# A change to a kernel

A Trainium2 kernel in raw Bass. Each change is traced through the code before it is run; then its result is given, and at the end why.

## The inputs

From the reference program:

~~~python
kernel_name = 'mk_recurrent_d4_jaxref_r8_c0a422'
~~~

The reference program's inputs, by name, type and shape:

~~~text
L0_attn_hidden_states: float32 [2, 1024, 128]
L0_attn_w_q: float32 [32, 128]
L0_attn_w_k: float32 [32, 128]
L0_attn_w_v: float32 [32, 128]
L0_attn_w_o: float32 [128, 32]
L0_attn_gate: float32 [1]
L0_attn_memory: float32 [32, 32]
L0_attn_memory_norm: float32 [32]
L0_ffn_cond: float32 [4, 512, 64]
L0_ffn_mask: float32 [4, 512]
L0_ffn_W_shared: float32 [128, 128]
L0_ffn_W_expert: float32 [128, 128]
L0_ffn_W_gate: float32 [128, 7]
L0_ffn_bias: float32 [128]
L1_attn_W_in: float32 [128, 512]
L1_attn_b_in: float32 [512]
L1_attn_W_xp: float32 [256, 64]
L1_attn_b_xp: float32 [64]
L1_attn_W_dt: float32 [256, 128]
L1_attn_b_dt: float32 [128]
L1_attn_W_out: float32 [256, 128]
L1_attn_b_out: float32 [128]
L1_attn_A_log: float32 [64]
L1_attn_D: float32 [128]
L1_ffn_norm_weight: float32 [128]
L1_ffn_router_w: float32 [8, 128]
L1_ffn_sw1: float32 [128, 512]
L1_ffn_sb1: float32 [512]
L1_ffn_sw2: float32 [512, 128]
L1_ffn_sb2: float32 [128]
L1_ffn_ew1: float32 [8, 128, 512]
L1_ffn_eb1: float32 [8, 512]
L1_ffn_ew2: float32 [8, 512, 128]
L1_ffn_eb2: float32 [8, 128]
L2_attn_w_G: float32 [8, 4, 128]
L2_attn_b_G: float32 [8, 4]
L2_attn_w_K: float32 [8, 64, 128]
L2_attn_w_V: float32 [8, 64, 128]
L2_attn_w_Q: float32 [8, 64, 128]
L2_attn_w_O: float32 [512, 128]
L2_attn_init_K_rec: float32 [4, 32, 64]
L2_attn_init_V_rec: float32 [4, 32, 64]
L2_ffn_W_r: float32 [128, 128]
L2_ffn_W_k: float32 [128, 128]
L2_ffn_W_v: float32 [128, 128]
L2_ffn_mu_r: float32 [128]
L2_ffn_mu_k: float32 [128]
L3_attn_w_qkv: float32 [192, 128]
L3_attn_w_out: float32 [128, 64]
L3_attn_b_out: float32 [128]
L3_ffn_router_w: float32 [16, 128]
L3_ffn_router_bias: float32 [16]
L3_ffn_up_proj: float32 [16, 128, 64]
L3_ffn_gate_proj: float32 [16, 128, 64]
L3_ffn_down_proj: float32 [16, 64, 128]
L3_ffn_sh_gate: float32 [128, 128]
L3_ffn_sh_up: float32 [128, 128]
L3_ffn_sh_down: float32 [128, 128]
~~~

## The kernel

This version passes the check below. Parts that the changes do not touch are left out, as marked.

~~~python
from contextlib import ExitStack
import numpy as np
import concourse.bass as bass
from concourse import mybir
ALU = mybir.AluOpType
ACT = mybir.ActivationFunctionType
AX = mybir.AxisListType
F32 = mybir.dt.float32
BF16 = mybir.dt.bfloat16
U32 = mybir.dt.uint32
B, T, D = 2, 1024, 128
P = 128
GT = 512
G = T // GT
CT = 128
# ... lines 16 to 22 left out
ST = 64
E1, H1 = 8, 512
HJ = H1 // P
# ... lines 26 to 31 stand in the diff
VT_JOBS = [[range(0, 8), range(8, 16), range(16, 17)], [range(17, 25), range(25, 33)]]
ROUTE3_STEPS = [{6: 1, 7: 1, 9: 2, 10: 3}, {0: 3, 1: 4}]
NORM0, VAR0 = {0: 0, 3: 1}, {5: 0, 6: 1}
LAG = 0
HID_UNDER = 4096
ROOM = 24200
PACK0 = [("wqk", 2 * DM), ("wkvg", KVG), ("wsh", D), ("wex", D), ("bias", 1), ("mnorm", DM),
         ("gate", 1)]
SMALL0 = [("mem", DM + 1), ("wo", D)]
PACK1 = [("win", 512), ("wdt", 2 * D), ("wxp", 2 * ST), ("wout", 2 * D), ("rw", E1), ("sw1", H1), ("sw2", HJ * D)]
BIAS1 = [("bin", 4), ("bdt", 1), ("bout", 1), ("dskip", 1), ("wn", 1), ("sb1", HJ), ("sb2", 1), ("eb1", E1 * HJ)]
SMALL1 = [("alog", 1), ("bxp", 1)]
PACK2 = [("wg", 32), ("wkv", NH * 128), ("wq", NH * DK), ("wo", 4 * D), ("init", NE * L),
# ... lines 45 to 66 stand in the diff
    return (np.concatenate([c[n].astype(np.float32) for n, _ in CONST], 1),
            np.concatenate([b[n].astype(mybir.dt.np(BF16)) for n, _ in CONSTB], 1))
def columns(pack):
    at, out = 0, {}
# ... lines 71 to 76 left out
        self.sem, self.count, self.reached = sem, 0, reached
    def step(self, *milestone, by=1):
        self.count += by
        if milestone:
            self.reached[milestone] = (self.sem.name, self.count)
        return self.sem, by
def four_layers(nc, known, x_in, cf, cb, p0, s0, p1, b1, s1, eb2, ew1, ew2, p2, bg, p3, wout3, out):
    reached = {}
    with ExitStack() as ctx:
        def sb(name, shape, dt=F32):
            return ctx.enter_context(nc.sbuf_tensor(name, shape, dt))
        sems = {}
        def sem(name):
            sems[name] = ctx.enter_context(nc.semaphore(name))
            return sems[name]
        def at(*milestone):
            name, value = known.get(milestone, ("next_x", 16))
            return sems[name], value
        def packed(tile, pack):
            where, _ = columns(pack)
# ... lines 97 to 114 left out
        K, KB = packed(const, CONST), packed(constb, CONSTB)
        ident = K["ident"]
        center = K["center"]
        mean = K["mean"]
        ones = K["ones"][0:ST]
        causal = K["causal"]
# ... lines 121 to 128 stand in the diff
        flag = sb("flag", [P, 4])
        half0 = sb("half0", [P, 1])
# ... lines 131 to 144 left out
        used, ends = [0], []
        def take(shape, parts=P, dt=F32):
            n = int(np.prod(shape))
            words = n if dt == F32 or dt == U32 else (n + 1) // 2
            v = room[0:parts, used[0]:used[0] + words]
            used[0] += words
            ends.append(used[0])
            if dt != F32:
                v = v.bitcast(dt)
            names = "abcd"[:len(shape)]
            if len(shape) == 1:
                return v
            return v.rearrange(f"p ({' '.join(names)}) -> p {' '.join(names)}", **dict(zip(names, shape)))
        used[0] = 0
# ... lines 159 to 182 left out
        L1_END = used[0]
# ... lines 184 to 202 left out
        used[0] = 0
        abc = take([NE, GB, L + 1])
        spare_a = used[0]
# ... lines 206 to 222 stand in the diff
        xs = take([3, GT])
        spare_d = used[0]
        yt = take([4, GT])
        xk = take([GT])
        of = xk
        used[0] = 0
# ... lines 229 to 239 left out
        used[0] = L1_END
# ... lines 241 to 244 left out
        used[0] = spare_b
# ... lines 246 to 250 left out
        used[0] = spare_a
        p3b = take([2, T])
        pt3 = take([2, C, P])
        ot3 = take([2, C, DK])
# ... lines 255 to 261 stand in the diff
        once_p = Steps(sem("once_tensor"), reached)
        once_v, once_a = Steps(sem("once_vector"), reached), Steps(sem("once_scalar"), reached)
        prog = {(e, l): Steps(sem(f"l{l}_{e}"), reached) for l in range(4)
                for e in ("tensor", "vector", "scalar", "gpsimd")}
        def gs(g):
            return slice(g * GT, (g + 1) * GT)
        def cs(c):
            return slice(c * CT, (c + 1) * CT)
        with nc.Block() as block:
            @block.sync
            def _(sp):
                xv = x_in.rearrange("b p t -> (b p) t")
                for name, pieces in (
# ... lines 275 to 279 left out
                    for dst, src in pieces:
                        sp.dma_start(dst, src).then_inc(ready[name], 16)
                sp.wait_ge(ready["first"], 16 * 5)
            @block.tensor
            def _(pe):
                pe.wait_ge(ready["input"], 16 * 2)
                for g in range(G):
                    nc.tensor.matmul(bank[g][:], center[:], x0[:, gs(g)], start=True, stop=True).then_inc(
                        *once_p.step("first xc", g))
                for g in range(G):
                    pe.wait_ge(*at("first sq", g))
                    nc.tensor.matmul(bank[G + g][:], mean[:], sq[:, g], start=True, stop=True).then_inc(
                        *once_p.step("first var", g))
            @block.gpsimd
            def _(pool):
# ... lines 295 to 300 left out
            def _(dve):
# ... lines 302 to 311 left out
                nc.vector.tensor_scalar(half0[:], W0["bias"], 0.5, None, ALU.mult).then_inc(*v.step())
# ... lines 313 to 341 left out
        with nc.Fori(0, B) as b:
            with nc.Block(no_gpsimd_drain=True) as block:
                rings = {"quick": [0, 1, 2, 3], "slow": [4, 5, 6, 7]}
                turn = {"quick": 0, "slow": 0}
                owner = {}
# ... lines 347 to 355 left out
                def _(sp):
# ... lines 357 to 366 left out
                def _(pe):
                    now = [0]
                    growing = set()
                    def step(*m):
                        growing.discard(m)
                        return prog["tensor", now[0]].step(*m)
                    def fresh(ring, *job):
                        while True:
                            i = rings[ring][turn[ring] % 4]
                            turn[ring] += 1
                            if owner.get(i) not in growing:
# ... lines 378 to 388 stand in the diff
                        pe.wait_ge(*at("x", l, g) if l else (next_x, 16))
                        src = x if l else x0
                        mm(fresh("slow", "xc", l, g)[:], center[:], src[:, gs(g)]).then_inc(*step("xc", l, g))
                    def variance(l, g):
                        pe.wait_ge(*at("sq", l, g))
                        mm(fresh("quick", "var", l, g)[:], mean[:], sq[:, g]).then_inc(*step("var", l, g))
# ... lines 395 to 539 left out
                    def layer2_rec(g):
# ... lines 541 to 548 left out
                        def spread(n):
                            he = n % NH * NE + n // NH
                            mm(fresh("quick", "gb", g, n)[:], sel_he[:, he:he + 1].to_broadcast([96, P]), g3[:]).then_inc(
                                *step("gb", g, n))
                        def project(n):
                            e, h = n // NH, n % NH
                            if h == 0:
                                accs[e] = fresh("slow", "gkv", g, e)
                            pe.wait_ge(*at("xs", g, n))
                            i = mm(accs[e][:], W2["wkv"][:, h * 128:(h + 1) * 128], xs[:, n % 3], start=h == 0,
                                   stop=h == NH - 1)
                            i.then_inc(*step("gkv", g, n))
# ... lines 561 to 571 left out
                    def layer2_att(g):
                        pe.wait_ge(*at("xk", g))
                        mm(fresh("quick", "r2", g)[:], W2["wr"], xr[:]).then_inc(*step("r2", g))
                        mm(fresh("quick", "k2", g)[:], W2["wk"], xk[:]).then_inc(*step("k2", g))
                        for n, blocks in enumerate(VT_JOBS[g]):
                            o = fresh("quick", "vt", g, n)
                            pe.wait_ge(*at("rec", g, NE - 1))
                            for k, blk in enumerate(blocks):
                                src = rec[64:128, blk, 1:L + 1].rearrange("p c e -> p (c e)")
# ... lines 581 to 645 stand in the diff
                            pe.wait_ge(ready["three"], 32)
                        pe.wait_ge(*at("xn", 3, g))
                        o = fresh("quick", "rt3", g)
                        for c in range(C):
                            i = mm(o[:, c * E3:(c + 1) * E3], xg[:, cs(c)], W3["rw"])
                        i.then_inc(*step("rt3", g))
                        yield
                        mm(fresh("quick", "qk3", g)[:], W3["wqk"], xg).then_inc(*step("qk3", g))
# ... lines 654 to 658 left out
                    def layer3(g):
                        xg = xn[3][:, gs(g)]
                        def score(c):
                            n = g * C + c
                            halves = (n + 4) // 4
                            pe.wait_ge(*at("k3", g))
                            for k in range(halves):
                                keys = min(GT, (n + 1) * CT - k * GT)
                                o = fresh("quick", "s3", n, k)
                                last = k == halves - 1
                                i = mm(o[:, 0:keys], q3[:, n * CT:(n + 1) * CT], k3[:, k * GT:k * GT + keys],
                                       stop=not last)
                                if last:
                                    i = mm(o[:, keys - CT:keys], identb[:], above[:], start=False)
                                i.then_inc(*step("s3", n, k))
                        def turned(c):
                            n = g * C + c
                            for k in range((n + 4) // 4):
                                o = fresh("quick", "pt3", n, k)
                                pe.wait_ge(*at("e3", n, k))
                                for j in range(min(4, n + 1 - 4 * k)):
                                    i = nc.tensor.transpose(o[:, cs(j)], p3b[:, n % 2, k * GT + j * CT:
                                                                             k * GT + (j + 1) * CT], ident[:])
                                i.then_inc(*step("pt3", n, k))
# ... lines 683 to 764 left out
                def psum(*job):
                    return bank[known.get(job + ("bank",), 0)]
                @block.scalar
                def _(act):
                    now = [0]
                    def step(*m):
                        return prog["scalar", now[0]].step(*m)
                    def after(*needs):
                        s = prog["scalar", now[0]]
                        if not s.count and now[0]:
                            s = prog["scalar", now[0] - 1]
                        if s.count:
                            act.wait_ge(s.sem, s.count)
                        for m in needs:
                            act.wait_ge(*at(*m))
                    def fn(o, i, f, bias=0.0, scale=1.0, **kw):
                        return nc.scalar.activation(o, i, f, bias=bias, scale=scale, **kw)
# ... lines 782 to 834 left out
                    def layer1(g):
                        def relus(e):
                            for j in range(1, HJ, 2):
# ... lines 838 to 843 left out
                                bias = W1["sb1"][:, j:j + 1] if e == E1 else W1["eb1"][:, e * HJ + j:e * HJ + j + 1]
# ... lines 845 to 850 left out
                        for j in range(4):
                            after(("xr", g, j), *([("tx1", g, j - 2)] if j >= 2 else [("tx1", 0, j + 2)] if g else []))
                            fn(tx[:, j % 2], psum("xr", g, j)[:], ACT.Tanh, scale=0.5,
                               bias=half1[:, j:j + 1]).then_inc(*step("tx", g, j))
# ... lines 855 to 858 left out
                        fn(dab[:], dab[:], ACT.Exp, scale=-1.0).then_inc(*step())
                        after()
                        fn(dab[:], dab[:], ACT.Ln, bias=1.0).then_inc(*step("dab", g))
                        after(("bx", g))
                        fn(bx[:, gs(g)], psum("bx", g)[0:ST], ACT.Identity, bias=S1["bxp"]).then_inc(
                            *step("bx", g, "read"))
                        fn(xd[:], xn[1][:, gs(g)], ACT.Identity, bias=W1["bout"], scale=W1["dskip"]).then_inc(
# ... lines 866 to 870 left out
                        fn(decay[:, gs(g)], psum("md", g)[0:ST], ACT.Exp, scale=neg_a[:]).then_inc(
# ... lines 872 to 876 left out
                        fn(ssum[:], psum("ss", g)[:], ACT.Copy).then_inc(*step("ssum", g))
                        reached[("ss", g, "read")] = reached[("ssum", g)]
                        after(("cbt", g))
                        fn(cbt1[:, g], psum("cbt", g)[0:E1], ACT.Copy).then_inc(*step("cbt_s", g))
# ... lines 881 to 886 left out
                    def gates(g):
                        after(("gt", g), *([("g3", 0)] if g else []))
                        fn(gfm[:, 0], psum("gt", g)[0:32], ACT.Exp, scale=-1.0, bias=neg_bg[:]).then_inc(
                            *step("gt", g, "read"))
                    def layer2_rec(g):
# ... lines 892 to 901 stand in the diff
                            fn(abc[:, e, :, 1:L + 1],
                               psum("ga", g, e)[:].rearrange("p (l c) -> p l c", c=L), ACT.Relu, scale=-1.0,
                               bias=1.0).then_inc(*step("abc", g, e))
                            reached[("ga", g, e, "read")] = reached[("abc", g, e)]
                        def summed(e):
                            after(("gkv", g, e * NH + NH - 1))
                            if e == 0 and g == 0:
                                act.wait_ge(*at("chains"))
                            fn(rec[:, 1 + g * GB:1 + (g + 1) * GB, 1:L + 1, e],
# ... lines 911 to 927 stand in the diff
                        after(("k2", g))
                        fn(kr[:], psum("k2", g)[:], ACT.Relu).then_inc(*step("k2", g, "read"))
# ... lines 930 to 974 stand in the diff
                        fn(k3[:, gs(g)], psum("qk3", g)[DK:P], ACT.Copy).then_inc(*step("k3", g))
# ... lines 976 to 978 left out
                        fn(v3[:, g * C:(g + 1) * C], psum("v3", g)[:, 0:C * DK].rearrange(
                            "p (c k) -> p c k", k=DK), ACT.Copy).then_inc(*step("v3_s", g))
                        reached[("v3", g, "read")] = reached[("v3_s", g)]
                        after(("gdiff3", g))
                        fn(w3s[:, g * C:(g + 1) * C, 1], w3s[:, g * C:(g + 1) * C, 0], ACT.Exp).then_inc(
                            *step("gexp3", g))
                    def layer3(g):
                        def probs(c):
                            n = g * C + c
                            halves = (n + 4) // 4
                            needs = [("mx3", n)]
                            if n >= 2:
                                needs.append(("pt3", n - 2, (n + 2) // 4 - 1))
                            after(*needs)
                            for k in range(halves):
                                keys = min(GT, (n + 1) * CT - k * GT)
                                fn(p3b[:, n % 2, k * GT:k * GT + keys], psum("s3", n, k)[:, 0:keys], ACT.Exp,
                                   bias=sm3[:, n, 0:1], accum_out=sm3[:, n, 1 + k:2 + k]).then_inc(
                                    *step("e3", n, k))
                                reached[("s3", n, k, "read")] = reached[("e3", n, k)]
                        def turned(c):
                            n = g * C + c
                            halves = (n + 4) // 4
                            for k in range(halves):
                                kc = min(4, n + 1 - 4 * k)
                                after(("pt3", n, k), *([("pv3", n - 1, (n + 3) // 4 - 1)] if n else []))
                                fn(pt3[:, k, 0:kc], psum("pt3", n, k)[:, 0:kc * CT].rearrange(
                                    "p (a b) -> p a b", b=CT), ACT.Copy).then_inc(*step("pt3_s", n, k))
# ... lines 1007 to 1013 stand in the diff
                                k = units[i]
                                needs = [("gate3", g, k)]
                                if i >= 2:
                                    needs.append(("hg3", g, units[i - 2]))
                                elif g:
                                    needs.append(("hg3", 0, EP3 - 1))
                                after(*needs)
                                fn(tg3[:, i % 2], psum("gate3", g, k)[:], ACT.Tanh, scale=0.5).then_inc(
                                    *step("tg3", g, k))
                            if i == 2:
                                after(("ct3", g))
                                fn(ct3[:, g], psum("ct3", g)[0:48].bitcast(BF16)[:, 0:GT], ACT.Copy).then_inc(
# ... lines 1026 to 1043 left out
                            if i == len(units):
                                after(("ob3", g))
                                fn(o3[:, g], psum("ob3", g)[0:DK], ACT.Copy).then_inc(*step("o3_s", g))
# ... lines 1047 to 1062 left out
                def _(dve):
                    now = [0]
                    v = nc.vector
                    def step(*m):
                        return prog["vector", now[0]].step(*m)
                    def after(*needs):
                        s = prog["vector", now[0]]
                        if not s.count and now[0]:
                            s = prog["vector", now[0] - 1]
                        if s.count:
                            dve.wait_ge(s.sem, s.count)
                        for m in needs:
                            dve.wait_ge(*at(*m))
# ... lines 1076 to 1342 left out
                    def layer2_rec(g):
                        side = shift(g)
                        for n in range(NE * NH):
# ... lines 1346 to 1360 left out
                            if n % NH == NH - 1 and n // NH >= 1:
                                scan(g, n // NH - 1)
                        scan(g, NE - 1)
                    def scan(g, e):
                        after(("gkv_s", g, e), ("abc", g, e))
                        r = rec[:, 1 + g * GB:1 + (g + 1) * GB].rearrange("p l c e -> p (l c) e")[:, :, e]
# ... lines 1367 to 1407 stand in the diff
                        after(("rt3", g))
                        v.tensor_tensor(lg3[:, cc], psum("rt3", g)[:, 0:C * E3].rearrange("p (c k) -> p c k", k=E3),
                                        W3["rb"].rearrange("p (a k) -> p a k", a=1).to_broadcast([P, C, E3]),
                                        ALU.add).then_inc(*step("rt3", g, "read"))
                        yield
                        top2(g, lg3, top3, idx3, idf3, E3)
# ... lines 1414 to 1420 left out
                        v.reciprocal(w3s[:, cc, 2], w3s[:, cc, 0]).then_inc(*step())
# ... lines 1422 to 1447 left out
                    def layer3(g):
                        def maxima(c):
                            n = g * C + c
                            halves = (n + 4) // 4
                            for k in range(halves):
                                keys = min(GT, (n + 1) * CT - k * GT)
                                after(("s3", n, k))
                                i = v.tensor_reduce(sm3[:, n, (3 if halves == 2 else 0) + k:][:, 0:1],
                                                    psum("s3", n, k)[:, 0:keys], AX.X, ALU.max, negate=True)
                                i.then_inc(*step(*(("mx3", n) if halves == 1 else ())))
                            if halves == 2:
                                after()
                                v.tensor_tensor(sm3[:, n, 0:1], sm3[:, n, 3:4], sm3[:, n, 4:5], ALU.min).then_inc(
                                    *step("mx3", n))
# ... lines 1462 to 1533 left out
                def _(pool):
                    now = [1]
                    def step(*m):
                        return prog["gpsimd", now[0]].step(*m)
                    for g in range(G):
# ... lines 1539 to 1550 left out
                        nc.gpsimd.tensor_tensor(xi[:, 1, gs(g)], xi[:, 1, gs(g)], sr[:, 1], ALU.mult).then_inc(
                            *step("z", g))
# ... lines 1553 to 1563 stand in the diff
                    nc.sync.sem_clear(s)
            nc.all_engine_barrier()
    return reached
def kernel(**inputs):
# ... lines 1568 to 1572 left out
    def col(v, p=P):
# ... lines 1574 to 1577 left out
        return np.concatenate(pieces, axis=1)
# ... lines 1579 to 1611 left out
    def build(known):
        nc = bacc.Bacc("TRN2", target_bir_lowering=False, num_devices=1)
        args = [nc.dram_tensor(k, v.shape, mybir.dt.from_np(v.dtype), kind="ExternalInput").ap() for k, v in given.items()]
        args.append(nc.dram_tensor("out_x", (B, P, T), F32, kind="ExternalOutput").ap())
        return nc, four_layers(nc, known, *args)
    _, known = build({})
    nc, _ = build(known)
    r = run(nc, [given], core_ids=[0])
    return np.ascontiguousarray(r.results[0]["out_x"].transpose(0, 2, 1))
~~~

## The check

Each version is built for the chip and then run in the instruction-level simulator with its race detector on. The run must end, and the outputs must be finite and agree with the reference within bounds. A version can fail by a data race, a semaphore race, a deadlock, NaN or inf, wrong values, a read of memory that it has not written, or a refusal by the build. The simulator fills memory that was never written with NaN and refuses most reads of bytes that still belong to an earlier tile.

## Change 1, to the kernel above

~~~diff
--- before.py
+++ after.py
@@ -26,6 +26,7 @@
 NH, NE, L, DK = 8, 4, 32, 64
 NB = T // L
 GB = GT // L
+MB = GB // 2
 E3, H3 = 16, 64
 EP3 = E3 // 2
 NEG = -1e30
@@ -45,22 +46,20 @@
          ("wr", D), ("wk", D), ("wv", D), ("mur", 1), ("muk", 1)]
 PACK3 = [("wqk", 2 * DK), ("wv", DK), ("bout", 1), ("rw", E3), ("rb", E3), ("gate", E3 * H3), ("up", E3 * H3),
          ("down", EP3 * D), ("shg", D), ("shu", D), ("shd", D)]
-CONST = [("ident", P), ("center", P), ("mean", P), ("causal", P), ("ones", P), ("iota", E3)]
-CONSTB = [("ident", P), ("above", P), ("sel_q", P), ("cage", NE * 2 * L), ("sel_p", EP3 * P), ("sel_e", NE),
-          ("sel_he", NH * NE)]
+CONST = [("ident", P), ("center", P), ("mean", P), ("causal", P), ("ones", P), ("iota", E3), ("older", L * NE),
+         ("older_t", L), ("newer_t", L)]
+CONSTB = [("ident", P), ("above", P), ("sel_p", EP3 * P), ("sel_e", NE), ("sel_he", NH * NE)]
 def constants():
     k = np.arange(P)
     eye = np.eye(P, dtype=np.float32)
     c = dict(ident=eye, center=eye - np.float32(1 / D), mean=np.full((P, P), 1 / D, np.float32),
              causal=(k[:, None] <= k[None]).astype(np.float32), ones=np.ones((P, P), np.float32),
              iota=np.repeat(np.arange(E3, dtype=np.float32)[None], P, 0))
-    q, key = np.arange(L), np.arange(2 * L)
-    cage = np.zeros((P, 2 * L), np.float32)
-    cage[:L] = np.where((key[None] > q[:, None]) & (key[None] <= q[:, None] + L), 0, NEG)
+    c["older"] = (k[None] // NE > k[:, None] % L).astype(np.float32)
+    c["older_t"] = (k[:, None] // NE > np.arange(L)[None]).astype(np.float32)
+    c["newer_t"] = 1 - c["older_t"]
     col = np.arange(P)
     b = dict(ident=eye, above=np.where(k[None] > k[:, None], np.float32(NEG), np.float32(0)),
-             sel_q=(k[:, None] == col[None] % L).astype(np.float32),
-             cage=np.repeat(cage, NE, 1),
              sel_p=(k[:, None, None] % 16 == 2 * np.arange(EP3)[None, :, None] + col[None, None] // H3).reshape(P, -1),
              sel_e=k[:, None] % NE == np.arange(NE)[None],
              sel_he=k[:, None] % 32 == np.arange(32)[None])
@@ -121,8 +120,8 @@
         iota8 = K["iota"]
         identb = KB["ident"]
         above = KB["above"]
-        sel_q = KB["sel_q"][0:L]
-        cage = KB["cage"][0:L]
+        older = K["older"].bitcast(U32)
+        older_t, newer_t = K["older_t"], K["newer_t"]
         sel_p = KB["sel_p"][0:48].rearrange("p (a b) -> p a b", b=P)
         sel_e = KB["sel_e"][0:96]
         sel_he = KB["sel_he"][0:96]
@@ -206,17 +205,18 @@
         rec = take([NB + 1, L + 1, NE])
         vt = take([NB + 1, DK])
         spare_b = used[0]
-        qf = take([GB, NH, L], DK)
-        prob = take([4, 2, 4 * 2 * L])
-        pt = take([3, GT])
-        smx = take([4, 6])
+        qf = take([GB, NH // 2, L])
+        krep = take([GB + 1, L * NE])
+        prob = take([3, 4, L * NE])
+        pt0 = take([2, 4, P])
+        pt1 = take([2, 4, P])
+        smx = take([4, 12])
         spare_c = used[0]
         dx = take([GT])
         xr = take([GT])
         kr = dx
         tr = take([GT])
-        assert used[0] <= L1_END
-        used[0] = L1_END
+        used[0] = max(used[0], L1_END)
         gfm = take([2, GT], 32)
         gb = take([2, GT], 32, BF16)
         g3 = take([GT], 96, BF16)
@@ -255,7 +255,8 @@
         o3 = take([2, GT], DK)
         assert used[0] <= spare_b, (used[0], spare_b)
         assert max(ends) <= ROOM, ends
-        bank = [ctx.enter_context(nc.psum_tensor(f"bank{i}", [P, GT], F32)) for i in range(8)]
+        banks = ctx.enter_context(nc.psum_tensor("bank", [P, 8, GT], F32))
+        bank = [banks[:, i] for i in range(8)]
         ready = {n: sem(f"loaded_{n}") for n in ("input", "first", "one", "experts", "two", "three")}
         next_x, stores = sem("next_x"), sem("stores")
         once = Steps(sem("once"), reached)
@@ -378,11 +379,24 @@
                                 break
                         if job[0] in ("ff", "s", "o3"):
                             growing.add(job)
-                        if i in owner:
-                            pe.wait_ge(*at(*owner[i], "read"))
+                        emptied(i)
                         owner[i] = job
                         reached[job + ("bank",)] = i
                         return bank[i]
+                    def emptied(i):
+                        if i in owner:
+                            pe.wait_ge(*at(*owner[i], "read"))
+                            if owner[i][0] == "pt":
+                                pe.wait_ge(*at(*owner[i], "copied"))
+                    def fresh_pair(*job):
+                        turn["quick"] += turn["quick"] % 2
+                        i = rings["quick"][turn["quick"] % 4]
+                        turn["quick"] += 2
+                        for k in (i, i + 1):
+                            emptied(k)
+                            owner[k] = job
+                        reached[job + ("bank",)] = i
+                        return bank[i], bank[i + 1]
                     def mm(o, lhsT, rhs, start=True, stop=True):
                         return nc.tensor.matmul(o, lhsT, rhs, start=start, stop=stop, skip_group_check=True)
                     def norm(l, g):
@@ -581,65 +595,67 @@
                                 i = nc.tensor.transpose(o[:, k * DK:(k + 1) * DK], src, ident[64:128, 64:128])
                             i.then_inc(*step("vt", g, n))
                         pv_bank = {}
-                        def score(l):
-                            lb = g * GB + l
-                            o = fresh("quick", "s2", g, l)
-                            mm(o[:].rearrange("p (a b) -> p a b", a=2), sel_q[:],
-                               cage[:].rearrange("p (a b) -> p a b", a=1).to_broadcast([L, 2, NE * 2 * L]), stop=False)
-                            if l == 0:
+                        def score(m):
+                            o = fresh_pair("s2", g, m)
+                            if m == 0:
                                 pe.wait_ge(*at("qf", g, 3))
-                            for hg in range(2):
-                                i = mm(o[:, hg * 256:hg * 256 + 256],
-                                       qf[:, l, 4 * hg:4 * hg + 4].rearrange("p h q -> p (h q)"),
-                                       rec[0:64, lb:lb + 2, 1:L + 1].rearrange("p b c e -> p b (c e)"),
-                                       start=False, stop=hg == 1)
-                            i.then_inc(*step("s2", g, l))
-                        def turned(l):
-                            o = fresh("quick", "pt", g, l)
-                            pe.wait_ge(*at("prob", g, l))
-                            for blk in range(2):
-                                for hg in range(2):
-                                    k = (blk * 2 + hg) * P
-                                    i = nc.tensor.transpose(o[:, k:k + P], prob[:, l % 4, hg, blk * P:(blk + 1) * P],
-                                                            ident[:])
-                            i.then_inc(*step("pt", g, l))
-                        def value(l):
-                            if l % 2 == 0:
-                                pv_bank[0] = fresh("slow", "pv", g, l // 2)
-                                if l == 0:
+                                pe.wait_ge(*at("krep", g, NE - 1))
+                            for li in range(2):
+                                l = 2 * m + li
+                                lb = g * GB + l
+                                mm(o[0][:, li * 256:li * 256 + 256], qf[0:64, l].rearrange("p j q -> p (j q)"),
+                                   rec[0:64, lb:lb + 2, 1:L + 1].rearrange("p b c e -> p b (c e)"))
+                                i = mm(o[1][:, li * 256:li * 256 + 256], qf[64:128, l].rearrange("p j q -> p (j q)"),
+                                       krep[64:128, l:l + 2].rearrange("p b k -> p (b k)"))
+                            i.then_inc(*step("s2", g, m))
+                        def turned(m):
+                            o = fresh("slow", "pt", g, m)
+                            pe.wait_ge(*at("prob", g, m))
+                            for k in range(4):
+                                i = nc.tensor.transpose(o[:, k * P:(k + 1) * P], prob[:, m % 3, k], ident[:])
+                            i.then_inc(*step("pt", g, m))
+                        def value(m):
+                            if m % 2 == 0:
+                                pv_bank[0] = fresh("slow", "pv", g, m // 2)
+                                if m == 0:
                                     pe.wait_ge(*at("vt_s", g, len(VT_JOBS[g]) - 1))
-                            o = pv_bank[0][0:DK, (l % 2) * 256:(l % 2) * 256 + 256]
-                            pe.wait_ge(*at("pt_s", g, l))
-                            for blk in range(2):
-                                i = mm(o, vt[:, g * GB + l + blk], pt[:, l % 3, blk * 256:(blk + 1) * 256],
-                                       start=blk == 0, stop=blk == 1)
-                            i.then_inc(*step("pv", g, l))
+                            pe.wait_ge(*at("pt0", g, m))
+                            pe.wait_ge(*at("pt1", g, m))
+                            for li in range(2):
+                                lb = g * GB + 2 * m + li
+                                cols = slice((m % 2) * 256 + li * P, (m % 2) * 256 + (li + 1) * P)
+                                for blk, keys in enumerate((pt0, pt1)):
+                                    for par in range(2):
+                                        i = mm(pv_bank[0][par * 64:par * 64 + 64, cols], vt[:, lb + blk],
+                                               keys[:, m % 2, par * 2 + li], start=blk == 0, stop=blk == 1)
+                            i.then_inc(*step("pv", g, m))
                         def project(half):
                             if half == 0:
                                 pv_bank[1] = fresh("slow", "s", 2, g)
                             t = slice(half * GT // 2, (half + 1) * GT // 2)
-                            pe.wait_ge(*at("yt", g, 4 * half + 3))
+                            pe.wait_ge(*at("yt", g, 2 * half + 1))
                             for j in range(4):
                                 i = mm(pv_bank[1][:, t], W2["wo"][:, cs(j)], yt[:, j, t], start=j == 0, stop=j == 3)
                             i.then_inc(*(step("s", 2, g) if half else step()))
                         entry = entry3(0)
-                        for l in range(GB + 7):
-                            if l == 2:
+                        for m in range(MB + 4):
+                            if m == 1:
                                 o = fresh("slow", "v2", g)
                                 pe.wait_ge(*at("kr", g))
                                 mm(o[:], W2["wv"], kr[:]).then_inc(*step("v2", g))
-                            if l == 6 and g == 0:
+                            if m == 3 and g == 0:
                                 gates(1)
-                            if l >= 6 and g == 1:
+                            if m >= 3 and g == 1:
                                 next(entry, None)
-                            if l < GB:
-                                score(l)
-                            if 3 <= l < GB + 3:
-                                turned(l - 3)
-                            if 5 <= l < GB + 5:
-                                value(l - 5)
-                            if l == 15 or l == GB + 6:
-                                project(l // 18)
+                            if m < MB:
+                                score(m)
+                            if 3 <= m < MB + 3:
+                                turned(m - 3)
+                            if 4 <= m:
+                                value(m - 4)
+                            if m == MB + 1:
+                                project(0)
+                        project(1)
                     def entry3(g):
                         xg = xn[3][:, gs(g)]
                         if g == 0:
@@ -892,10 +908,9 @@
                         if g == 0:
                             after(("x", 2, 1))
                         def query(j):
-                            after(("q2", g, j), *([("s2", 0, GB - 1)] if g else []))
-                            for half in range(2):
-                                fn(qf[:, :, 2 * j + half], psum("q2", g, j)[half * 64:half * 64 + 64].rearrange(
-                                    "p (l q) -> p l q", q=L), ACT.Copy, scale=DK ** -0.5).then_inc(*step("qf", g, j))
+                            after(("q2", g, j), *([("s2", 0, MB - 1)] if g else []))
+                            fn(qf[:, :, j], psum("q2", g, j)[:].rearrange("p (l q) -> p l q", q=L), ACT.Copy,
+                               scale=DK ** -0.5).then_inc(*step("qf", g, j))
                             reached[("q2", g, j, "read")] = reached[("qf", g, j)]
                         def decays(e):
                             after(("ga", g, e), *([("rec", 0, NE - 1)] if g else []))
@@ -911,17 +926,31 @@
                                psum("gkv", g, e)[:].rearrange("p (l c) -> p l c", c=L), ACT.Copy).then_inc(
                                 *step("gkv_s", g, e))
                             reached[("gkv", g, e, "read")] = reached[("gkv_s", g, e)]
+                        def again(e):
+                            after(("rec", g, e), *([("s2", 0, MB - 1)] if g else []))
+                            fn(krep[64:128, 1:GB + 1].rearrange("p b (c e) -> p b c e", e=NE)[:, :, :, e],
+                               rec[0:64, 1 + g * GB:1 + (g + 1) * GB, 1:L + 1, e], ACT.Copy).then_inc(
+                                *step("krep", g, e))
+                        def first_block():
+                            after(*([("s2", 0, MB - 1)] if g else []))
+                            fn(krep[64:128, 0].rearrange("p (c e) -> p c e", e=NE), rec[0:64, g * GB, 1:L + 1],
+                               ACT.Copy).then_inc(*step())
                         coming = (2, 1) if g == 0 else (3, 0)
                         for i in range(4):
                             decays(i)
                             if i == 3:
                                 summed(0)
                             query(i)
+                        first_block()
                         square(*coming)
                         summed(1)
                         rsqrt(*coming)
                         summed(2)
+                        again(0)
                         summed(3)
+                        again(1)
+                        again(2)
+                        again(3)
                     def layer2_att(g):
                         after(("r2", g))
                         fn(tr[:], psum("r2", g)[:], ACT.Tanh, scale=0.5).then_inc(*step("r2", g, "read"))
@@ -930,45 +959,48 @@
                         after()
                         fn(kr[:], kr[:], ACT.Square).then_inc(*step("kr", g))
                         for n, blocks in enumerate(VT_JOBS[g]):
-                            after(("vt", g, n), *([("pv", 0, GB - 1)] if g else []))
+                            after(("vt", g, n), *([("pv", 0, MB - 1)] if g else []))
                             k = len(blocks)
                             fn(vt[:, blocks[0]:blocks[0] + k], psum("vt", g, n)[:, 0:k * DK].rearrange(
                                 "p (a b) -> p a b", b=DK), ACT.Copy).then_inc(*step("vt_s", g, n))
                             reached[("vt", g, n, "read")] = reached[("vt_s", g, n)]
-                        def probs(l):
-                            needs = [("mx2", g, l)]
-                            if l >= 4:
-                                needs.append(("pt", g, l - 4))
+                        def probs(m):
+                            needs = [("mx2", g, m)]
+                            if m >= 3:
+                                needs.append(("pt", g, m - 3))
                             elif g == 1:
-                                needs.append(("pt", 0, GB - 1))
+                                needs.append(("pt", 0, MB - 1))
                             after(*needs)
-                            for hg in range(2):
-                                fn(prob[:, l % 4, hg], psum("s2", g, l)[:, hg * 256:hg * 256 + 256], ACT.Exp,
-                                   bias=smx[:, l % 4, hg:hg + 1],
-                                   accum_out=smx[:, l % 4, 2 + hg:3 + hg]).then_inc(*step("e2", g, l))
-                            reached[("s2", g, l, "read")] = reached[("e2", g, l)]
-                        def turned(l):
-                            needs = [("pt", g, l)]
-                            if l >= 3:
-                                needs.append(("pv", g, l - 3))
+                            i = known.get(("s2", g, m, "bank"), 0)
+                            for par in range(2):
+                                for li in range(2):
+                                    k = par * 2 + li
+                                    fn(prob[:, m % 3, k], bank[i + par][:, li * 256 + P:li * 256 + 2 * P], ACT.Exp,
+                                       bias=smx[:, m % 4, k:k + 1],
+                                       accum_out=smx[:, m % 4, 4 + k:5 + k]).then_inc(*step("e2", g, m))
+                            reached[("s2", g, m, "read")] = reached[("e2", g, m)]
+                        def turned(m):
+                            needs = [("pt", g, m)]
+                            if m >= 2:
+                                needs.append(("pv", g, m - 2))
                             elif g == 1:
-                                needs.append(("pv", 0, GB - 1))
+                                needs.append(("pv", 0, MB - 1))
                             after(*needs)
-                            fn(pt[:, l % 3], psum("pt", g, l)[:], ACT.Copy).then_inc(*step("pt_s", g, l))
-                            reached[("pt", g, l, "read")] = reached[("pt_s", g, l)]
+                            fn(pt0[:, m % 2], psum("pt", g, m)[:].rearrange("p (k q) -> p k q", q=P), ACT.Copy).then_inc(
+                                *step("pt", g, m, "copied"))
                         ahead = entry3(0)
-                        for l in range(GB + 3):
-                            if l == 6:
+                        for m in range(MB + 3):
+                            if m == 3:
                                 after(("of", g), *([("x", 3, 0)] if g else []))
                                 fn(tz[:], of[:], ACT.Tanh, scale=0.25).then_inc(*step("tz", 2, g))
-                            if l == 7 and g == 0:
+                            if m == 4 and g == 0:
                                 gates(1)
-                            if l >= 7 and g == 1:
+                            if m >= 4 and g == 1:
                                 next(ahead, None)
-                            if l < GB:
-                                probs(l)
-                            if l >= 3:
-                                turned(l - 3)
+                            if m < MB:
+                                probs(m)
+                            if m >= 3:
+                                turned(m - 3)
                     def entry3(g):
                         after(("qk3", g), *([("gkv", 1, NE * NH - 1)] if g == 0 else []))
                         fn(q3[:, gs(g)], psum("qk3", g)[0:DK], ACT.Copy, scale=DK ** -0.5).then_inc(*step())
@@ -1007,7 +1039,7 @@
                                 reached[("pt3", n, k, "read")] = reached[("pt3_s", n, k)]
                         units = [EP3] + list(range(EP3))
                         if g == 0:
-                            after(("pv", 1, GB - 1))
+                            after(("pv", 1, MB - 1))
                         ahead = entry3(1)
                         for i in range(len(units) + 2):
                             if i < len(units):
@@ -1367,41 +1399,60 @@
                         a = abc[:, e].rearrange("p l c -> p (l c)")
                         v.tensor_tensor_scan(r, a, r, 0.0, ALU.mult, ALU.add).then_inc(*step("rec", g, e))
                     def layer2_att(g):
-                        def maxima(l):
-                            needs = [("s2", g, l)]
+                        def maxima(m):
+                            after(("s2", g, m))
+                            i = known.get(("s2", g, m, "bank"), 0)
+                            both = banks[:, i:i + 2].rearrange("p a (l b k) -> p (a l) b k", l=2, b=2)
+                            v.copy_predicated(both[:, :, 1], older.rearrange("p (a k) -> p a k", a=1).to_broadcast(
+                                [P, 4, L * NE]), both[:, :, 0]).then_inc(*step())
+                            after()
+                            v.tensor_reduce(smx[:, m % 4, 0:4], both[:, :, 1], AX.X, ALU.max, negate=True).then_inc(
+                                *step("mx2", g, m))
+                        def sums(m):
+                            needs = [("e2", g, m)]
+                            if m >= 4:
+                                needs.append(("prob", g, m - 4))
+                            elif g:
+                                needs.append(("prob", 0, MB + m - 4))
                             after(*needs)
-                            v.tensor_reduce(smx[:, l % 4, 0:2], psum("s2", g, l)[:].rearrange(
-                                "p (a b) -> p a b", a=2), AX.X, ALU.max, negate=True).then_inc(*step("mx2", g, l))
-                        def sums(l):
-                            needs = [("e2", g, l)]
-                            if l >= 4:
-                                needs.append(("prob", g, l - 4))
+                            v.reciprocal(smx[:, m % 4, 8:12], smx[:, m % 4, 4:8]).then_inc(*step("rc2", g, m))
+                        def newer(m):
+                            needs = [("pt", g, m)]
+                            if m >= 2:
+                                needs.append(("pv", g, m - 2))
                             elif g:
-                                needs.append(("prob", 0, GB + l - 4))
+                                needs.append(("pv", 0, MB - 1))
                             after(*needs)
-                            v.reciprocal(smx[:, l % 4, 4:6], smx[:, l % 4, 2:4]).then_inc(*step("rc2", g, l))
-                        def out_rows(l2):
-                            after(("pv", g, 2 * l2 + 1), *([("s", 2, 0)] if g else []))
-                            src = psum("pv", g, l2)[0:DK].rearrange("p (l h a q) -> p h a l q", l=2, h=4, a=2)
-                            t = slice(2 * l2 * L, 2 * (l2 + 1) * L)
-                            for half in range(2):
-                                v.tensor_copy(yt[half * 64:half * 64 + 64, :, t].rearrange("p h (l q) -> p h l q", q=L),
-                                              src[:, :, half]).then_inc(*step("yt", g, l2))
-                            reached[("pv", g, l2, "read")] = reached[("yt", g, l2)]
+                            v.tensor_tensor(pt1[:, m % 2].rearrange("p k (j q) -> p (k j) q", q=L),
+                                            psum("pt", g, m)[:].rearrange("p (k q) -> p k q", q=L),
+                                            newer_t.rearrange("p (a q) -> p a q", a=1).to_broadcast([P, 16, L]),
+                                            ALU.mult).then_inc(*step("pt1", g, m))
+                            reached[("pt", g, m, "read")] = reached[("pt1", g, m)]
+                        def out_rows(n):
+                            after(("pv", g, 2 * n + 1), *([("s", 2, 0)] if g else []))
+                            t = slice(n * 4 * L, (n + 1) * 4 * L)
+                            v.tensor_copy(yt[:, :, t].rearrange("p j (l q) -> p j l q", q=L),
+                                          psum("pv", g, n)[:].rearrange("p (l j q) -> p j l q", l=4, j=4)).then_inc(
+                                *step("yt", g, n))
+                            reached[("pv", g, n, "read")] = reached[("yt", g, n)]
                         side, ahead = mixed(g), route3(0) if g else gates(1)
                         if g:
                             dve.wait_ge(ready["three"], 32)
-                        for l in range(GB + 7):
-                            if l >= 8 if g == 0 else l in (6, 7) or l >= 10:
+                        for m in range(MB + 5):
+                            if m in (3, 4) or m >= 6 if g else m >= 4:
                                 next(ahead, None)
-                            if l < GB:
-                                maxima(l)
-                            if 4 <= l <= 8:
+                            if m < MB:
+                                maxima(m)
+                            if 2 <= m <= 4:
                                 next(side, None)
-                            if 1 <= l < GB + 1:
-                                sums(l - 1)
-                            if l >= 7 and l % 2 == 1 and (l - 7) // 2 < GB // 2:
-                                out_rows((l - 7) // 2)
+                            if 1 <= m < MB + 1:
+                                sums(m - 1)
+                            if 3 <= m < MB + 3:
+                                newer(m - 3)
+                            if m >= 6 and m % 2 == 0:
+                                out_rows((m - 6) // 2)
+                        for _ in ahead:
+                            pass
                         finish(2, g, hz[:], 0.25)
                     def route3(g):
                         cc = slice(g * C, (g + 1) * C)
@@ -1553,11 +1604,18 @@
                         reached[("zp", g)] = reached[("z", g)]
                     now[0] = 2
                     for g in range(G):
-                        for l in range(GB):
-                            pool.wait_ge(*at("rc2", g, l))
-                            nc.gpsimd.tensor_tensor(prob[:, l % 4], prob[:, l % 4],
-                                                    smx[:, l % 4, 4:6].rearrange("p (a b) -> p a b", b=1).to_broadcast(
-                                                        [P, 2, 4 * 2 * L]), ALU.mult).then_inc(*step("prob", g, l))
+                        for m in range(MB + 3):
+                            if m < MB:
+                                pool.wait_ge(*at("rc2", g, m))
+                                nc.gpsimd.tensor_tensor(prob[:, m % 3], prob[:, m % 3],
+                                                        smx[:, m % 4, 8:12].rearrange("p (a b) -> p a b", b=1).to_broadcast(
+                                                            [P, 4, L * NE]), ALU.mult).then_inc(*step("prob", g, m))
+                            if m >= 3:
+                                n = m - 3
+                                pool.wait_ge(*at("pt", g, n, "copied"))
+                                old = pt0[:, n % 2].rearrange("p k (j q) -> p (k j) q", q=L)
+                                nc.gpsimd.tensor_tensor(old, old, older_t.rearrange("p (a q) -> p a q", a=1).to_broadcast(
+                                    [P, 16, L]), ALU.mult).then_inc(*step("pt0", g, n))
             nc.all_engine_barrier()
             for name, s in sems.items():
                 if not name.startswith(("once", "loaded")):
~~~

### Trace

1. Hunks in order.
 - MB = 8. CONST gains `older`, `older_t`, `newer_t`; CONSTB loses `sel_q` and `cage`.
 - Room layout: `qf` on 128 partitions, new `krep`, `prob` 3x4x128, `pt0`/`pt1`, `smx` 4x12. The L1_END assert becomes a max.
 - PSUM becomes one tensor `banks` with eight views.
 - PE: `emptied`, `fresh_pair`; score, turned and value run per pair of blocks.
 - ACT: `query`, `again`, `first_block`, `probs`, `turned`.
 - DVE: `maxima` with copy_predicated, `sums`, `newer`, `out_rows`.
 - Pool: scale of `prob`, mask of `pt0`.

2. Constants. Added: 128+32+32 = 192 fp32 words. Removed: 128+256 = 384 bf16, which is 192 words. The total is unchanged. `older` is [128,128] fp32 of 0/1 viewed as U32; 1.0 has a nonzero bit pattern, so it serves as a mask. All three are loaded with the constant tile.

3. Room. New: qf 2048, krep 17*128 = 2176, prob 1536, pt0+pt1 2048, smx 48, total 7856 words. Old: 4096+2048+1536+24 = 7704. Growth is 152 words. `used[0] = max(used[0], L1_END)` moves gfm and its successors past any overflow. The later views at L1_END and the total against ROOM are in left-out lines; nothing printed decides them.

4. Does the predicated copy reproduce the cage? Query row p = j*32+q, key column k = c*4+e. `older` is c > q. Block 0 of a pair is the previous block, block 1 the current one. Where c > q the previous score replaces the current one. The cage allowed key > q and key <= q+32: the same 32 positions. `newer_t` and `older_t` apply the split after the transpose, where the partition is the key. The values agree. Operands: mask in SBUF, one data tensor in PSUM, fp32 output in PSUM; the one-PSUM-input rule of the Trainium skill's PSUM page is kept.

5. Heads. `q2` job j holds heads 2j and 2j+1 in its halves; qf[half*64, l, j] keeps that. Rows 64:128 of qf meet krep[64:128], copied from rec[0:64] by ACT. The even and odd matmuls use different row tiles, but write o[0] and o[1], different banks. `pv` rows par*64 and columns (l j q) are copied to yt[:, j], which matches `wo`.

6. Accumulation in `value`: blk 0 par 0 (start), blk 0 par 1 (start), blk 1 par 0, blk 1 par 1. The par 1 start clears quadrants 2-3 only, so the par 0 group in quadrants 0-1 survives. The li=1 start comes after li=0 is complete. This closes.

7. Are the new milestones recorded under the names waited for? ("krep",g,3), ("qf",g,3), ("prob",g,m), ("pt0",g,m), ("pt1",g,m), ("pt",g,m,"copied") and ("yt",g,2*half+1), with n up to 3, all have a step. ("pt",g,m,"read") and ("s2",g,m,"read") are set in `reached`. No printed wait falls back to next_x.

8. Reuse in SBUF. prob slot m%3: ACT waits pt(m-3). smx slot m%4: maxima(m) follows sums(m-4), which waited for e2(m-4); sums(m) waits prob(m-4), and for g=1 prob(0, MB+m-4), the same slot. pt0 and pt1 slot m%2: both writers wait pv(m-2). krep for g=1 waits s2(0,7).

9. Slow ring, first g, slots a..d: v2 a, pt0 b, pt1 c, pv0 d, pt2 a, pt3 b, pv1 c, pt4 d, pt5 a, pv2 b, pt6 c, s d, pt7 a, pv3 b. At m=7 pt4 needs yt 0; DVE at m=6 runs out_rows(0), needing pv(1) from PE m=5. At m=9 pt6 needs yt 1, from DVE m=8, needing pv(3) of PE m=7. At m=10 pv3 needs yt 2, from DVE m=10, needing pt7 and pv(5), both earlier on PE. project(1) needs yt 3 from DVE m=12, after pv(7) of PE m=11. No cycle there.

10. Quick ring for g=1: s2(0) takes 0-1, s2(1) 2-3, s2(2) 0-1, rt3 slot 2, s2(3) 0-1, qk3 slot 2, s2(4) 0-1 if nothing else intervenes. s2(4) then needs e2(3), which ACT issues after the wait for ("of",g) at m==3. DVE makes `of` inside `mixed`, called at m=2,3,4. A second-call `of` precedes maxima(4) and closes; a third-call one would not. The body of `mixed` is left out, as is its number of yields against three calls instead of five. This stays undecided.

11. Who reads the `pt` bank? PE writes it and increments ("pt",g,m). ACT: `needs = [("pt", g, m)]`, then `fn(pt0[:, m % 2], psum("pt", g, m)[:]...`. DVE: `needs = [("pt", g, m)]`, then `v.tensor_tensor(pt1[:, m % 2]..., psum("pt", g, m)[:]...`. Both read all 128 partitions and the whole bank. Does anything order these two reads?

12. DVE's other need is pv(m-2); ACT's is pv(m-2) as well. `after` adds only each engine's own last count. For m=0, g=0 both wait for pt alone. Neither waits for "copied" or "pt1" of the other. Earlier links, such as mx2(m+3), precede both reads and do not separate them. `emptied` waits for both, but it protects only the next PE write. When pt(0) fires, ACT may be at turned(0) after probs(3) and DVE at newer(0) after sums(2); with ready neighbours the two overlap.

13. The Trainium skill's PSUM page states that any two of TensorE, ScalarE and VectorE on one bank and quadrant at once collide, a ScalarE read with a VectorE read included, with wrong data for the readers. The s2 and s3 banks, by contrast, have DVE first and ACT after mx2 or mx3. This suspicion does not close: eight pairs per g are unordered.

14. Forecast. The arithmetic, names, accumulation and slow ring hold. The clearest printed fault is the unordered pair of reads of one PSUM bank by ACT and DVE, met from the first turned block. Whether read against read is flagged, and the left-out `mixed`, are the uncertainties. A bank conflict is the likeliest first failure; if it passes, the riskiest access is this double read, with only `emptied` ordering it against the next write.

Verdict before the run: it fails with a data race (chance of passing: 42 in 100).

### Result

The version failed with a data race.

~~~text
PsumBankConflict: PSUM bank conflict (core 0): Activation READ(bank) and the earlier DVE READ(bank) both use PSUM bank 5, partitions 0-31, and nothing orders them: the earlier instruction is DVE instruction #309 and engine Activation is only synchronized with DVE instructions through #307.
Prior Instruction I-3641 : DVE TensorTensor wait:S[l2_tensor]>=86 out=[dt.float32@arena_set+15364:[[24200, 128], [1, 512]]] in=[dt.float32@bank_set+2560:[[4096, 128], [1, 512]], dt.float32@const_set+816:[[848, 128], [0, 16], [1, 32]]] op=AluOpType.mult  update:S[l2_vector]++1
Current Instruction I-2436 : ACT Activation wait:S[l2_tensor]>=86 out=[dt.float32@arena_set+14340:[[24200, 128], [1, 512]]] in=[dt.float32@bank_set+2560:[[4096, 128], [1, 512]], 0, 1, 0] func=ActivationFunctionType.Copy  update:S[l2_scalar]++1
~~~

## Trying a fix

Steps 11 to 13 found this. Bank 5 is `bank_set+2560`; DVE #309 is `newer` writing `pt1`, while I-2436 is ACT `turned` writing `pt0`. Both wait only for `l2_tensor` 86. ACT must wait for `pt1`, because making DVE wait could deadlock behind ACT's `of`.

~~~diff
--- before.py
+++ after.py
@@ -981,5 +981,5 @@
                             reached[("s2", g, m, "read")] = reached[("e2", g, m)]
                         def turned(m):
-                            needs = [("pt", g, m)]
+                            needs = [("pt", g, m), ("pt1", g, m)]
                             if m >= 2:
                                 needs.append(("pv", g, m - 2))
~~~

Every `pt` bank is now read by DVE first and by ACT after `pt1`. `newer(m)` needs `pv` of m-2 and earlier ACT work, so the printed order has no cycle, even if `of` comes from the third `mixed` call. No space changes. The risks are a left-out `route3` segment that waits for a later ACT `entry3` segment, the quick ring of step 10, and faults hidden behind the first message. Chance of passing: 66 in 100.

The patched version passed the check.

The pass confirms that the missing order was the fault, and the rest of the change passes with it; the patched version was not run on a chip. It cures the fault and gives up the overlap of the two reads. "Both wait only for `l2_tensor` 86" is too strong: `after` also waits for the engine's own last count. "ACT must wait" is unproven: a DVE wait for "copied" would also order the two reads, and whether it deadlocks turns on the left-out `mixed`. `of` is made by DVE; ACT only waits for it. "No cycle, even if `of` comes from the third `mixed` call" holds only for the added wait: by step 10 such an `of` could already close a cycle through the quick ring.

## Why change 1 failed

Two engines may not access one PSUM bank and quadrant at once, even if both only read. The message shows that the check counts such a pair, and the Trainium skill's PSUM page gives the rule. Before the change ACT's copy into `pt` was the bank's only reader.

A chip would be harmed if the reads overlapped: the page reports a `PSUM_COLLISION`, with wrong data for the readers. Not run on a chip.

The trace in hindsight. The forecast was right. Steps 11 to 13 decided it, and they hold. The recounts agree: 7856 against 7704 words, growth 152; the slow-ring slots, if the left-out `gates` takes none of that ring; eight pairs per g, of which the message reports one.

Step 14's doubt whether read against read is flagged is settled by the message. Steps 3 and 10 rested on left-out lines. The failing version built, so step 3's total fits `ROOM`; whether the later views at `L1_END` clash with the overflow rests on left-out lines, and the patched version passed with that layout. The patched version leaves `mixed` and its three calls alone, only adds a wait, and passed, so step 10's suspected deadlock does not occur.

To carry over. When a change gives a PSUM bank a second reader on another engine, and the two reads share a quadrant, check that some chain of waits starts one read only after the other has finished; waits that guard only the next matmul into the bank do not order the two reads.
